# GpSimd share of the layer-3 low-part splits: nonzero tile counts and a separate product buffer

A Trainium2 kernel in raw Bass, reviewed for correctness before it was run.

## The reference

~~~python
import numpy as np
import jax
import jax.numpy as jnp
def _softmax(x, axis=-1):
    return jax.nn.softmax(x, axis=axis)
def _gelu(x):
    return jax.nn.gelu(x, approximate=True)
def _silu(x):
    return jax.nn.silu(x)
def _sigmoid(x):
    return jax.nn.sigmoid(x)
def _layernorm(x, axis=-1, eps=1e-5):
    m = jnp.mean(x, axis=axis, keepdims=True)
    v = jnp.var(x, axis=axis, keepdims=True)
    return (x - m) / jnp.sqrt(v + eps)
def _scatter_add(tgt, idx, src, axis=0):
    return tgt.at[idx].add(src)
def _segment_sum(src, seg, n):
    return jax.ops.segment_sum(src, seg, n)
kernel_name = 'mk_adj_preln_d4_adj_256_60f615'
def setup_inputs(seed: int = 0):
    np.random.seed(seed)
    _w = jnp.asarray
    def _rec_inputs():
        import jax
        import jax.numpy as jnp
        _gk = jax.random.key(seed)
        x = -0.0005207 + 1.001 * jax.random.normal(jax.random.fold_in(_gk, 1), (3327, 256), jnp.float32)
        _w = (1.0 + jnp.arange(3327, dtype=jnp.float32)) ** -0.5
        _w = _w / _w.mean()
        _pij = jnp.clip(0.00240457 * _w[:, None] * _w[None, :], 0.0, 1.0)
        _a = jax.random.uniform(jax.random.fold_in(_gk, 2), (3327, 3327)) < _pij
        _a = jnp.logical_or(_a, jnp.eye(3327, dtype=bool))
        _af = _a.astype(jnp.float32)
        _af = _af * jax.random.uniform(jax.random.fold_in(_gk, 3), (3327, 3327), jnp.float32, 0.05, 1)
        adj = _af
        return x, adj
    x, adj = _rec_inputs()
    def _L0_gnn_setup():
        import jax, jax.numpy as jnp
        import numpy as np
        N, F, OUT = (8192, 256, 256)
        key = jax.random.key(seed)
        k1, k2, k3, k4 = jax.random.split(key, 4)
        features = jax.random.normal(k1, (N, F), dtype=jnp.float32)
        adj = jax.random.uniform(k2, (N, N), dtype=jnp.float32)
        gain = float(np.sqrt(2.0))
        b_n = gain * np.sqrt(6.0 / (F + F))
        neigh_W = jax.random.uniform(k3, (F, F), dtype=jnp.float32, minval=-b_n, maxval=b_n)
        b_l = gain * np.sqrt(6.0 / (2 * F + OUT))
        lin_W = jax.random.uniform(k4, (OUT, 2 * F), dtype=jnp.float32, minval=-b_l, maxval=b_l)
        return {'features': features, 'adj': adj, 'neigh_W': neigh_W, 'lin_W': lin_W}
    _L0_gnn_all = _L0_gnn_setup()
    _L0_gnn_in = {k: v for k, v in _L0_gnn_all.items() if k in ('neigh_W', 'lin_W', )}
    del _L0_gnn_all
    def _L1_gnn_setup():
        import jax, jax.numpy as jnp
        import numpy as np
        N = 6144
        HID = 256
        T = 700
        DENSITY = 0.05
        key = jax.random.key(seed)
        k1, k2, k3, k4, k5, k6 = jax.random.split(key, 6)
        h = jax.random.normal(k1, (N, HID), dtype=jnp.float32)
        a = jax.random.uniform(k2, (N, N), dtype=jnp.float32)
        mask = jax.random.uniform(k3, (N, N)) < DENSITY
        adj = jnp.where(mask, a, 0.0)
        simlar = jax.random.normal(k4, (N, N), dtype=jnp.float32)
        s = 1.0 / np.sqrt(HID)
        W_proj = jax.random.uniform(k5, (HID, HID), minval=-s, maxval=s, dtype=jnp.float32)
        b_proj = jnp.zeros((HID,), dtype=jnp.float32)
        W_gcn = jax.random.uniform(k6, (HID, HID), minval=-s, maxval=s, dtype=jnp.float32)
        b_gcn = jnp.zeros((HID,), dtype=jnp.float32)
        return {'h': h, 'adj': adj, 'simlar': simlar, 'W_proj': W_proj, 'b_proj': b_proj, 'W_gcn': W_gcn, 'b_gcn': b_gcn}
    _L1_gnn_all = _L1_gnn_setup()
    _L1_gnn_in = {k: v for k, v in _L1_gnn_all.items() if k in ('W_proj', 'b_proj', 'W_gcn', 'b_gcn', )}
    del _L1_gnn_all
    def _L2_gnn_setup():
        import jax, jax.numpy as jnp
        import numpy as np
        N = 20000
        D = 256
        F = 256
        K = F // 8
        key = jax.random.key(seed)
        k1, k2, k3, k4, k5 = jax.random.split(key, 5)
        h = jax.random.normal(k1, (N, D), dtype=jnp.float32)
        adj = jax.random.uniform(k2, (N, N), dtype=jnp.float32)
        W1 = jax.random.normal(k3, (D, K), dtype=jnp.float32) * 0.05
        W2 = jax.random.normal(k4, (K, D, F), dtype=jnp.float32) * 0.05
        b = jax.random.normal(k5, (K, F), dtype=jnp.float32) * 0.05
        return {'h': h, 'adj': adj, 'W1': W1, 'W2': W2, 'b': b}
    _L2_gnn_all = _L2_gnn_setup()
    _L2_gnn_in = {k: v for k, v in _L2_gnn_all.items() if k in ('W1', 'W2', 'b', )}
    del _L2_gnn_all
    def _L3_gnn_setup():
        import jax, jax.numpy as jnp
        import numpy as np
        N = 8192
        EMB = 256
        EDGE_P = 0.004
        LN_EPS = 1e-05
        def _layernorm(h, g, b):
            mu = jnp.mean(h, axis=-1, keepdims=True)
            var = jnp.mean(jnp.square(h - mu), axis=-1, keepdims=True)
            return (h - mu) * jax.lax.rsqrt(var + LN_EPS) * g + b
        key = jax.random.key(seed)
        ks = jax.random.split(key, 10)
        x = jax.random.normal(ks[0], (N, EMB), dtype=jnp.float32)
        adj = (jax.random.uniform(ks[1], (N, N)) < EDGE_P).astype(jnp.float32)
        adj = jnp.fill_diagonal(adj, 1.0, inplace=False)
        s = 1.0 / np.sqrt(EMB)
        W1 = jax.random.normal(ks[2], (EMB, EMB), dtype=jnp.float32) * s
        b1 = jax.random.normal(ks[3], (EMB,), dtype=jnp.float32) * s
        W2 = jax.random.normal(ks[4], (EMB, EMB), dtype=jnp.float32) * s
        b2 = jax.random.normal(ks[5], (EMB,), dtype=jnp.float32) * s
        W3 = jax.random.normal(ks[6], (EMB, EMB), dtype=jnp.float32) * s
        b3 = jax.random.normal(ks[7], (EMB,), dtype=jnp.float32) * s
        ones = jnp.ones((EMB,), jnp.float32)
        zeros = jnp.zeros((EMB,), jnp.float32)
        return {'x': x, 'adj': adj, 'W1': W1, 'b1': b1, 'W2': W2, 'b2': b2, 'W3': W3, 'b3': b3, 'g1': ones, 'be1': zeros, 'g2': ones, 'be2': zeros, 'g3': ones, 'be3': zeros}
    _L3_gnn_all = _L3_gnn_setup()
    _L3_gnn_in = {k: v for k, v in _L3_gnn_all.items() if k in ('W1', 'b1', 'W2', 'b2', 'W3', 'b3', 'g1', 'be1', 'g2', 'be2', 'g3', 'be3', )}
    del _L3_gnn_all
    return {
        "x": x,
        "adj": adj,
        "L0_gnn_neigh_W": _L0_gnn_in["neigh_W"],
        "L0_gnn_lin_W": _L0_gnn_in["lin_W"],
        "L1_gnn_W_proj": _L1_gnn_in["W_proj"],
        "L1_gnn_b_proj": _L1_gnn_in["b_proj"],
        "L1_gnn_W_gcn": _L1_gnn_in["W_gcn"],
        "L1_gnn_b_gcn": _L1_gnn_in["b_gcn"],
        "L2_gnn_W1": _L2_gnn_in["W1"],
        "L2_gnn_W2": _L2_gnn_in["W2"],
        "L2_gnn_b": _L2_gnn_in["b"],
        "L3_gnn_W1": _L3_gnn_in["W1"],
        "L3_gnn_b1": _L3_gnn_in["b1"],
        "L3_gnn_W2": _L3_gnn_in["W2"],
        "L3_gnn_b2": _L3_gnn_in["b2"],
        "L3_gnn_W3": _L3_gnn_in["W3"],
        "L3_gnn_b3": _L3_gnn_in["b3"],
        "L3_gnn_g1": _L3_gnn_in["g1"],
        "L3_gnn_be1": _L3_gnn_in["be1"],
        "L3_gnn_g2": _L3_gnn_in["g2"],
        "L3_gnn_be2": _L3_gnn_in["be2"],
        "L3_gnn_g3": _L3_gnn_in["g3"],
        "L3_gnn_be3": _L3_gnn_in["be3"],
    }
def reference(x, adj, L0_gnn_neigh_W, L0_gnn_lin_W, L1_gnn_W_proj, L1_gnn_b_proj, L1_gnn_W_gcn, L1_gnn_b_gcn, L2_gnn_W1, L2_gnn_W2, L2_gnn_b, L3_gnn_W1, L3_gnn_b1, L3_gnn_W2, L3_gnn_b2, L3_gnn_W3, L3_gnn_b3, L3_gnn_g1, L3_gnn_be1, L3_gnn_g2, L3_gnn_be2, L3_gnn_g3, L3_gnn_be3):
    import jax
    import jax.numpy as jnp
    def _L0_gnn_ref(features, adj, neigh_W, lin_W):
        import jax, jax.numpy as jnp
        import numpy as np
        N, F, OUT = (8192, 256, 256)
        h = features @ neigh_W.T
        deg = adj.sum(axis=1, keepdims=True) + 1.0
        h = adj @ h / deg
        z = jnp.concatenate([features, h], axis=-1) @ lin_W.T
        return z
    def _L1_gnn_ref(h, adj, simlar, W_proj, b_proj, W_gcn, b_gcn):
        import jax, jax.numpy as jnp
        import numpy as np
        N = 6144
        HID = 256
        T = 700
        DENSITY = 0.05
        sim = jnp.tanh(adj * simlar)
        filt = sim * (adj > 0).astype(sim.dtype)
        vals, idx = jax.lax.top_k(filt, T)
        nnz = jnp.sum(filt != 0, axis=1)
        keep = jnp.arange(T)[None, :] < nnz[:, None]
        rows = jnp.arange(filt.shape[0])[:, None]
        new_adj = jnp.zeros_like(filt).at[rows, idx].set(jnp.where(keep, vals, 0.0))
        h2 = jnp.tanh(h @ W_proj + b_proj)
        feat = jax.nn.relu(new_adj @ (h2 @ W_gcn) + b_gcn)
        return feat
    def _L2_gnn_ref(h, adj, W1, W2, b):
        import jax, jax.numpy as jnp
        import numpy as np
        N = 20000
        D = 256
        F = 256
        K = F // 8
        node = h @ W1
        hw = jnp.einsum('nc,kcf->nkf', h, W2)
        x = jnp.einsum('nk,nkf->nf', node, hw)
        x = adj @ x
        x = x + node @ b
        return jax.nn.relu(x)
    def _L3_gnn_ref(x, adj, W1, b1, W2, b2, W3, b3, g1, be1, g2, be2, g3, be3):
        import jax, jax.numpy as jnp
        import numpy as np
        N = 8192
        EMB = 256
        EDGE_P = 0.004
        LN_EPS = 1e-05
        def _layernorm(h, g, b):
            mu = jnp.mean(h, axis=-1, keepdims=True)
            var = jnp.mean(jnp.square(h - mu), axis=-1, keepdims=True)
            return (h - mu) * jax.lax.rsqrt(var + LN_EPS) * g + b
        dinv = jnp.sum(adj, axis=-1) ** (-0.5)
        A = adj * dinv[:, None] * dinv[None, :]
        h1 = x @ W1 + b1
        n1 = _layernorm(jax.nn.relu(A @ h1) + h1, g1, be1)
        h2 = n1 @ W2 + b2
        n2 = _layernorm(jax.nn.relu(A @ h2) + n1, g2, be2)
        h3 = n2 @ W3 + b3
        n3 = _layernorm(jax.nn.relu(A @ h3) + n2, g3, be3)
        return n3
    h = jnp.maximum(_layernorm(x, axis=-1), 0.0)
    x = x + _L0_gnn_ref(h, adj, L0_gnn_neigh_W, L0_gnn_lin_W)
    h = jnp.maximum(_layernorm(x, axis=-1), 0.0)
    x = x + _L1_gnn_ref(h, adj, adj, L1_gnn_W_proj, L1_gnn_b_proj, L1_gnn_W_gcn, L1_gnn_b_gcn)
    h = jnp.maximum(_layernorm(x, axis=-1), 0.0)
    x = x + _L2_gnn_ref(h, adj, L2_gnn_W1, L2_gnn_W2, L2_gnn_b)
    h = jnp.maximum(_layernorm(x, axis=-1), 0.0)
    x = x + _L3_gnn_ref(h, adj, L3_gnn_W1, L3_gnn_b1, L3_gnn_W2, L3_gnn_b2, L3_gnn_W3, L3_gnn_b3, L3_gnn_g1, L3_gnn_be1, L3_gnn_g2, L3_gnn_be2, L3_gnn_g3, L3_gnn_be3)
    return x
_drawn_inputs = setup_inputs
def setup_inputs(seed=0):
    import zlib
    import numpy as np
    out = dict(_drawn_inputs(seed))
    spreads = {'L1_gnn_b_proj': (0.0, 0.1),
     'L1_gnn_b_gcn': (0.0, 0.1),
     'L3_gnn_g1': (1.0, 0.2),
     'L3_gnn_be1': (0.0, 0.34),
     'L3_gnn_g2': (1.0, 0.2),
     'L3_gnn_be2': (0.0, 0.371),
     'L3_gnn_g3': (1.0, 0.2),
     'L3_gnn_be3': (0.0, 0.435)}
    factors = {'L3_gnn_b1': 3.032, 'L3_gnn_b2': 7.935, 'L3_gnn_b3': 7.334}
    for name, (base, spread) in spreads.items():
        noise = np.random.default_rng([zlib.crc32(name.encode()), seed]).standard_normal(out[name].shape)
        drawn = base * np.exp(spread * noise) if base else spread * noise
        out[name] = jnp.asarray(drawn.astype(out[name].dtype))
    for name, factor in factors.items():
        out[name] = (out[name] * factor).astype(out[name].dtype)
    return out
~~~

## The kernel before

This version passed the check below.

Parts that the change does not touch are left out, as marked.

~~~python
from contextlib import ExitStack
import concourse.bass as bass
from concourse import mybir
F32 = mybir.dt.float32
F32R = mybir.dt.float32r
BF16 = mybir.dt.bfloat16
I32 = mybir.dt.int32
ALU = mybir.AluOpType
ACT = mybir.ActivationFunctionType
AX = mybir.AxisListType
P = 128
N = 3327
T = (N + P - 1) // P
NP = T * P
F = 256
C = F // P
HB = T // 2
K = 32
TOP = 700
NBITS = 31
ONE = 4
HC = 2 * F + ONE
EPS = 1e-5
LAYER0, LAYER1, LAYER2, LAYER3A, LAYER3B, LAYER3C = range(6)
PRIME = 2
RAW_PRIME = 4
AHEAD = 6
TAIL = AHEAD + (T - 2 - AHEAD) % 4
EIN_PRIME = 2 * T
# ... lines 30 to 32 left out
        self.t = 2 * u + s
    def next(self):
        return Tile(self.u, 1) if self.s == 0 else Tile(self.u + 1, 0)
    def prev(self):
        return Tile(self.u, 0) if self.s == 1 else Tile(self.u - 1, 1)
    def before(self, t):
        return not isinstance(self.t, int) or self.t < t
LAST = Tile(T // 2 - 1, 1)
def tiles(eng, step, tail=2, pairs=1, before_tail=None):
    step(Tile(0, 0))
    step(Tile(0, 1))
    with eng.Fori(0, (T - tail - 2) // (2 * pairs)) as v:
        for i in range(pairs):
            step(Tile(pairs * v + 1 + i, 0))
            step(Tile(pairs * v + 1 + i, 1))
    if before_tail:
        before_tail()
    for t in range(T - tail, T):
        step(Tile(t // 2, t % 2) if t < T - 1 else LAST)
def beyond(value):
    return not isinstance(value, int) or value > 0
def column(buf, t):
    return buf[:, t:t + 1] if isinstance(t, int) else buf[:, bass.ds(t, 1)]
def build(nc, x, adjn, adjb, adjf, neigh_w, lin_wt, w_proj, b_proj, w_gcn, b_gcn, e_w1, e_w2, e_b, w1, b1, w2, b2, w3, b3,
          g1, be1, g2, be2, g3, be3, out):
    with ExitStack() as ctx:
        def sb(name, shape, dt=F32):
            return ctx.enter_context(nc.sbuf_tensor(name, shape, dt))
        def sem(name):
            return ctx.enter_context(nc.semaphore(name))
        base = -(-nc.sbuf_base // 32) * 32
        X = sb("X", [P, T, F])
        H = sb("H", [P, T, HC], F32R)
        h_at = base + T * F * 4
        hn_at = h_at + T * HC * 4
        r_at = hn_at + T * F * 4
        HN = sb("HN", [P, T, F])
        R = sb("R", [P, T, F])
        ring_at = r_at + T * F * 4
        half = HB * P
        RAW = sb("RAW", [P, 2, half])
        HI = sb("HI", [P, 2, half], F32R)
        LO = sb("LO", [P, 2, half], F32R)
        def at(name, shape, dt, offset):
            return nc.alloc_sbuf_tensor_at(name, shape, dt, offset=offset)
        NZ = at("NZ", [P, 2, half], BF16, r_at)
        RAWX = at("RAWX", [P, 2, half], F32, r_at + 4 * half)
        ACC = at("ACC", [P, T, F], F32, r_at)
        hi_at = ring_at + 8 * half
        EW = at("EW", [P, 2, C, 2 * F], F32, hi_at)
        EHI, ELO = ([at(f"E{part}{s}", [P, C, 2 * F], F32R, hi_at + 8 * F * C * (2 + 2 * s + i)) for s in range(2)]
                    for i, part in enumerate(("HI", "LO")))
        FROW = at("FROW", [P, NP], F32, h_at)
        FVAL = at("FVAL", [P, NP], F32, h_at + 4 * NP)
        FTMP = at("FTMP", [P, NP], F32, h_at + 8 * NP)
        FKEEP = at("FKEEP", [P, NP], F32, h_at + 12 * NP)
        early_at = -(-nc.sbuf_base // 32) * 32
        W = sb("W", [P, C, 2 * F])
        H2 = sb("H2", [P, F])
        H2HI = sb("H2HI", [P, F], F32R)
        H2LO = sb("H2LO", [P, F], F32R)
        WLO = sb("WLO", [P, C, 2 * F], F32R)
        EN = sb("EN", [P, C, K])
        ENHI = sb("ENHI", [P, C, K], F32R)
        ENLO = sb("ENLO", [P, C, K], F32R)
        SPARE = sb("SPARE", [P, half - (C * 2 * F + 3 * C * K)])
        RAWY = at("RAWY", [P, half], F32, early_at)
        RAWZ = at("RAWZ", [P, half], F32, early_at + 4 * (C * 2 * F + 3 * F))
        WHI = sb("WHI", [P, C, 2 * F], F32R)
        WONE = sb("WONE", [P, C, F])
        WONE_CUT = (WHI[:, 0, :].rearrange("p (a f) -> p a f", a=C), WHI[:, 1, :].rearrange("p (a f) -> p a f", a=C))
        BIAS = sb("BIAS", [P, F])
        GAIN = sb("GAIN", [P, F])
        SHIFT = sb("SHIFT", [P, F])
        BPC = sb("BPC", [P, C])
        NB = sb("NB", [P, F])
        CROSS = sb("CROSS", [P, F])
        SUM = sb("SUM", [P, F])
        SUM2 = sb("SUM2", [P, F])
        CMAX = sb("CMAX", [P, 1])
        CALL = sb("CALL", [P, 1])
        FLAG = sb("FLAG", [P, 1], I32)
        BITS = sb("BITS", [P, NBITS], I32)
        VBITS = sb("VBITS", [P, 1], I32)
        CAND = sb("CAND", [P, 1], I32)
        TAKE = sb("TAKE", [P, 1], I32)
        FCNT = sb("FCNT", [P, 1])
        ROOM = sb("ROOM", [P, 1])
        Y = sb("Y", [P, F])
        ROW = sb("ROW", [P, F])
        HTHI = sb("HTHI", [P, F], F32R)
        HTLO = sb("HTLO", [P, F], F32R)
        NODE = sb("NODE", [P, T, K])
        NST = sb("NST", [P, P])
        NTT = sb("NTT", [P, P])
        IDN = sb("IDN", [P, P])
        ONEB = sb("ONEB", [P, 2], BF16)
        DEG = sb("DEG", [P, T])
        CNT = sb("CNT", [P, T])
        PAD = sb("PAD", [P, T])
        DINV = sb("DINV", [P, T])
        RDEG = sb("RDEG", [P, 1])
        HALF = sb("HALF", [P, T])
        MINUS = sb("MINUS", [P, 1])
        EPSC = sb("EPSC", [P, 1])
        IDLE = sb("IDLE", [P, 2])
        ST = sb("ST", [P, 6])
        ST0 = sb("ST0", [P, 2, 6])
        MV = sb("MV", [P, 2])
        MV0 = sb("MV0", [P, 2, 2])
        NM0 = sb("NM0", [P, T])
        VE = sb("VE", [P, T])
        RSTD = sb("RSTD", [P, T])
        NMR = sb("NMR", [P, T])
        NM = sb("NM", [P, 1])
        bank = [ctx.enter_context(nc.psum_tensor(f"bank{i}", [P, 512], F32)) for i in range(8)]
        pacc = bank[0:2]
        pt = bank[2]
        pd = bank[3]
        pcnt = bank[4:6]
        pcross = bank[6:8]
        pnode = bank[6]
        pturn = bank[4:6]
        pein = bank[4:8]
        prow = [bank[2], bank[4]]
        pden = [bank[3], bank[5]]
        x_in = [sem("x_in0"), sem("x_in1")]
        const_in, w0_in, par_in = sem("const_in"), sem("w0_in"), sem("par_in")
        nb_set, pool_set, ones_set, ident_set = sem("nb_set"), sem("pool_set"), sem("ones_set"), sem("ident_set")
        wc_done, wc_kept, w_hi, w_lo = sem("wc_done"), sem("wc_kept"), sem("w_hi"), sem("w_lo")
        st0_done, mv0_done, ve0_done, nm0_done, rstd0_done, nmr0_done = (
            sem("st0_done"), sem("mv0_done"), sem("ve0_done"), sem("nm0_done"), sem("rstd0_done"), sem("nmr0_done"))
        row0_ready, rt0_done, hthi0, htlo0, dense0_done, h0_hi, h0_lo, x0_added = (
            sem("row0_ready"), sem("rt0_done"), sem("hthi0"), sem("htlo0"), sem("dense0_done"), sem("h0_hi"),
            sem("h0_lo"), sem("x0_added"))
        raw_in = [sem(f"raw_in{i}") for i in range(4)]
        hi_ready, lo_ready, hi_used, lo_used = sem("hi_ready"), sem("lo_ready"), sem("hi_used"), sem("lo_used")
        nz_ready, nz_used = sem("nz_ready"), sem("nz_used")
        sq_ready, th_ready = sem("sq_ready"), sem("th_ready")
        cross_ready, sum_ready, sum2_ready, y_ready = (
            sem("cross_ready"), sem("sum_ready"), sem("sum2_ready"), sem("y_ready"))
        deg_kept, deg1_kept, rdeg_kept, cnt_kept = sem("deg_kept"), sem("deg1_kept"), sem("rdeg_kept"), sem("cnt_kept")
        st_done, mv_done, ve_done, rstd_done, nm_done, nmr_done = (
            sem("st_done"), sem("mv_done"), sem("ve_done"), sem("rstd_done"), sem("nm_done"), sem("nmr_done"))
        z_ready, zg_ready = sem("z_ready"), sem("zg_ready")
        row_ready, row_kept = sem("row_ready"), sem("row_kept")
        rt_done, hthi_ready, htlo_ready = sem("rt_done"), sem("hthi_ready"), sem("htlo_ready")
        ht_kept, crossb_ready = sem("ht_kept"), sem("crossb_ready")
        cmax_done, call_done, flag_done, bits_set = sem("cmax_done"), sem("call_done"), sem("flag_done"), sem("bits_set")
        frow_in, fsq_done, fval_done, fbit_done, fkeep_done, fturned, fout_ready, fout_done, frow_again = (
            sem("frow_in"), sem("fsq_done"), sem("fval_done"), sem("fbit_done"), sem("fkeep_done"), sem("fturned"),
            sem("fout_ready"), sem("fout_done"), sem("frow_again"))
        proj_done, tanh_done, h2hi_ready, h2lo_ready = (
            sem("proj_done"), sem("tanh_done"), sem("h2hi_ready"), sem("h2lo_ready"))
        dense_done, dense_kept = sem("dense_done"), sem("dense_kept")
        nst_ready, nt_done, ntt_ready = sem("nst_ready"), sem("nt_done"), sem("ntt_ready")
        dinv_pad, dinv_done = sem("dinv_pad"), sem("dinv_done")
        split_hi, split_lo, split_lo_pool, prod_ready = sem("split_hi"), sem("split_lo"), sem("split_lo_pool"), sem("prod_ready")
        ew_in = [sem("ew_in0"), sem("ew_in1")]
        ehi_ready, elo_ready = sem("ehi_ready"), sem("elo_ready")
        ein_done, ein_added = sem("ein_done"), sem("ein_added")
        out_ready, out_done = sem("out_ready"), sem("out_done")
        block = ctx.enter_context(nc.Block())
        def past(p, phases):
            return T * len([q for q in phases if q < p])
        ALL = range(6)
        DENSE = (LAYER0, LAYER1, LAYER2, LAYER3A, LAYER3B)
        L3 = (LAYER3A, LAYER3B, LAYER3C)
        E_GROUPS = K // 2
        POOL_FIRST, POOL_SECOND = 0, 0
        FBLOCKS = -(-T // 4)
        def raw_of(p, k, q):
            if k.s == 0:
                return RAW[:, q, :]
            return RAWX[:, q, :] if p <= LAYER1 else (RAWY, RAWZ)[q][:, :]
        def raw_landed(p, k):
            return 16 * (T // 2 * p + k.u + 1)
        def main_of(p, s):
            return pacc[s][:, 0:F]
        def cross_of(p, s):
            return pcross[s][:, 0:F] if p == LAYER0 else pacc[s][:, F:2 * F]
        def hi_of(j):
            return H[:, j, 0:F]
        def lo_of(j):
            return H[:, j, F + ONE:HC]
        def cuts_before(p):
            return 0 if p == LAYER1 else T * p
        FIRST_CUTS = 5
        def by_pool(p):
            if p == LAYER1:
                return list(range(7))
            return [*range(POOL_FIRST), *range(HB, HB + POOL_SECOND)] if p in L3 else []
        def low_parts(p, j):
            pool = j in by_pool(p)
            before = sum(len(by_pool(q)) for q in range(p))
            same = len([i for i in range(j + 1) if (i in by_pool(p)) == pool])
            return (split_lo_pool, before + same) if pool else (split_lo, cuts_before(p) - before + same)
        def cut_source(p):
            return {LAYER1: HN, LAYER2: ACC, LAYER3A: R, LAYER3B: HN, LAYER3C: HN}[p]
        OVERLAP = (LAYER1, LAYER3A, LAYER3B, LAYER3C)
        def weight(w, k=None):
            return WONE[:, :, :] if k is None else W[:, :, k * F:(k + 1) * F], w.rearrange("(a p) f -> p a f", p=P)
        def spread(buf, v):
            return buf[:, :], v.rearrange("(a f) -> a f", a=1).to_broadcast([P, F])
        loads_of = {
            LAYER0: [weight(w_proj, 0), weight(w_gcn, 1)],
            LAYER1: [spread(BIAS, b_gcn)],
            LAYER2: [weight(w1), spread(BIAS, b1)],
            LAYER3A: [weight(w2), spread(BIAS, b2), spread(GAIN, g1), spread(SHIFT, be1)],
            LAYER3B: [weight(w3), spread(BIAS, b3), spread(GAIN, g2), spread(SHIFT, be2)],
            LAYER3C: [spread(GAIN, g3), spread(SHIFT, be3)],
        }
        def par_count(p):
            return 16 * sum(len(loads_of[q]) for q in range(p + 1))
        @block.sync
        def _(sp):
            def load(p, k, source):
                for q in range(2):
                    n = 2 * T * p + 2 * k.t + q
                    sp.wait_ge(lo_ready, n + 1)
                    sp.dma_start(raw_of(p, k, q), source[k.t, :, q * half:(q + 1) * half]).then_inc(
                        raw_in[2 * k.s + q], 16)
            def load_all(p, source, first=0):
                with sp.Fori(first, T // 2) as u:
                    load(p, Tile(u, 0), source)
                    load(p, Tile(u, 1), source)
            sp.dma_start(R[:, T - 4:T - 2, :], neigh_w.rearrange("(a p) f -> p a f", p=P)).then_inc(w0_in, 16)
            sp.dma_start(R[:, T - 2:T, :], lin_wt[F:2 * F, :].rearrange("(a p) f -> p a f", p=P)).then_inc(w0_in, 16)
            sp.dma_start(W[:, :, F:2 * F], lin_wt[0:F, :].rearrange("(a p) f -> p a f", p=P)).then_inc(w0_in, 16)
            xs = x.rearrange("p (t f) -> p t f", t=T)
            sp.dma_start(X[:, 0:AHEAD, :], xs[:, 0:AHEAD, :]).then_inc(x_in[0], 16)
            sp.dma_start(X[:, AHEAD:T, :], xs[:, AHEAD:T, :]).then_inc(x_in[1], 16)
            load(LAYER0, Tile(0, 0), adjb)
            sp.dma_start(EN[:, :, :], e_w1.rearrange("(a p) k -> p a k", p=P)).then_inc(const_in, 16)
            sp.dma_start(BPC[:, :], b_proj).then_inc(const_in, 16)
            sp.wait_ge(nb_set, 1)
            sp.dma_start(NB[0:K, :], e_b).then_inc(const_in, 16)
            load(LAYER0, Tile(0, 1), adjb)
            load_all(LAYER0, adjb, 1)
            load(LAYER1, Tile(0, 0), adjb)
            load(LAYER1, Tile(0, 1), adjb)
            sp.wait_ge(flag_done, 1)
            flag = sp.value_load(FLAG[0:1, 0:1], min_val=0, max_val=1)
            with sp.If(flag):
                sp.wait_ge(lo_used, PRIME + 2 * T)
                with sp.Fori(0, T) as t:
                    sp.wait_ge(fout_done, 16 * (t + 1))
                    sp.dma_start(FROW[:, :], adjn[t]).then_inc(frow_in, 16)
                    sp.wait_ge(fout_ready, FBLOCKS * (t + 1))
                    sp.dma_start(adjf[t], FTMP[:, :]).then_inc(fout_done, 16)
                sp.wait_ge(fout_done, 16 * (T + 1))
                for s in range(2):
                    for q in range(2):
                        sp.wait_ge(raw_in[2 * s + q], raw_landed(LAYER1, Tile(0, s)))
                        sp.dma_start(raw_of(LAYER1, Tile(0, s), q), adjf[s, :, q * half:(q + 1) * half]).then_inc(
                            frow_again, 16)
                load_all(LAYER1, adjf, 1)
            with sp.Else():
                load_all(LAYER1, adjb, 1)
            sp.wait_ge(lo_ready, RAW_PRIME + 2 * T * LAYER2 - 1)
            sp.wait_ge(hi_used, PRIME + 2 * T * LAYER2 - 1)
            sp.dma_start(EW[:, 0, :, :], e_w2[0]).then_inc(ew_in[0], 16)
            sp.wait_ge(lo_ready, RAW_PRIME + 2 * T * LAYER2)
            sp.wait_ge(hi_used, PRIME + 2 * T * LAYER2)
            sp.dma_start(EW[:, 1, :, :], e_w2[1]).then_inc(ew_in[1], 16)
            with sp.Fori(1, E_GROUPS // 2) as g:
                for s in range(2):
                    sp.wait_ge(elo_ready, 2 * g + s - 1)
                    sp.dma_start(EW[:, s, :, :], e_w2[2 * g + s]).then_inc(ew_in[s], 16)
            sp.wait_ge(dense_done, T * LAYER2)
            for p in (LAYER2, LAYER3A, LAYER3B, LAYER3C):
                load_all(p, adjb)
        @block.gpsimd
        def _(pool):
            nc.gpsimd.memset(NB[:, :], 0.0).then_inc(nb_set, 1)
            nc.gpsimd.memset(IDN[:, :], 0.0).then_inc(ident_set, 1)
            nc.gpsimd.memset(PAD[:, :], 0.0).then_inc(ident_set, 1)
            nc.gpsimd.memset(HALF[:, :], -0.5).then_inc(pool_set, 1)
            nc.gpsimd.memset(NST[:, :], 0.0).then_inc(pool_set, 1)
            nc.gpsimd.memset(MINUS[:, :], -1.0).then_inc(pool_set, 1)
            nc.gpsimd.memset(EPSC[:, :], EPS).then_inc(pool_set, 1)
            pool.wait_ge(ident_set, 2)
            nc.gpsimd.affine_select(out=IDN[:, :], in_=IDN[:, :], compare_op=ALU.not_equal, fill=1.0, base=0,
                                    pattern=[[-1, P]], channel_multiplier=1).then_inc(ident_set, 1)
            nc.gpsimd.affine_select(out=PAD[:, :], in_=PAD[:, :], compare_op=ALU.is_gt, fill=1.0, base=N,
                                    pattern=[[-P, T]], channel_multiplier=-1).then_inc(ident_set, 1)
            for b in range(NBITS):
                nc.gpsimd.memset(BITS[:, b:b + 1], 1 << (NBITS - 1 - b)).then_inc(bits_set, 1)
            pool.wait_ge(pool_set, 4)
            def norm0(k):
                pool.wait_ge(mv0_done, k.t + 1)
                nc.gpsimd.tensor_tensor(column(VE, k.t), MV0[:, k.s, 1:2], EPSC[:, :], ALU.add).then_inc(ve0_done, 1)
                nc.gpsimd.tensor_tensor(column(NM0, k.t), MV0[:, k.s, 0:1], MINUS[:, :], ALU.mult).then_inc(nm0_done, 1)
                pool.wait_ge(ve0_done, k.t + 1)
                nc.gpsimd.tensor_tensor(column(RSTD, k.t), column(VE, k.t), HALF[:, 0:1], ALU.pow).then_inc(rstd0_done, 1)
                pool.wait_ge(rstd0_done, k.t + 1)
                pool.wait_ge(nm0_done, k.t + 1)
                nc.gpsimd.tensor_tensor(column(NMR, k.t), column(NM0, k.t), column(RSTD, k.t), ALU.mult).then_inc(
                    nmr0_done, 1)
            tiles(pool, norm0, TAIL, 2)
            for p in ALL:
                def norm(k):
                    n = T * p + k.t
                    after = p + 1 if p + 1 in L3 else None
                    if after and k is LAST:
                        for j in by_pool(after):
                            src = cut_source(after)
                            pool.wait_ge(split_hi, cuts_before(after) + j + 1)
                            nc.gpsimd.tensor_tensor(lo_of(j).bitcast(F32), src[:, j, :], DINV[:, j:j + 1].to_broadcast([P, F]),
                                                    ALU.mult).then_inc(prod_ready, 1)
                            pool.wait_ge(prod_ready, low_parts(after, j)[1] - len(by_pool(LAYER1)))
                            nc.gpsimd.tensor_tensor(lo_of(j), lo_of(j).bitcast(F32), hi_of(j).bitcast(F32), ALU.subtract).then_inc(
                                split_lo_pool, 1)
                    if p == LAYER0 and k is LAST:
                        pool.wait_ge(cmax_done, 1)
                        nc.gpsimd.partition_all_reduce(CALL[:, :], CMAX[:, :], P, bass.bass_isa.ReduceOp.max).then_inc(
                            call_done, 1)
                        for j in by_pool(LAYER1):
                            pool.wait_ge(split_hi, j + 1)
                            nc.gpsimd.tensor_tensor(lo_of(j), HN[:, j, :], hi_of(j).bitcast(F32), ALU.subtract).then_inc(
                                split_lo_pool, 1)
                    if p == LAYER1 and isinstance(k.t, int) and k.t == 1:
                        pool.wait_ge(deg_kept, T)
                        pool.wait_ge(ident_set, 4)
                        nc.gpsimd.tensor_tensor(DEG[:, :], DEG[:, :], PAD[:, :], ALU.add).then_inc(dinv_pad, 1)
                        pool.wait_ge(dinv_pad, 1)
                        nc.gpsimd.tensor_tensor(DINV[:, :], DEG[:, :], HALF[:, :], ALU.pow).then_inc(dinv_done, 1)
                    if p == LAYER1:
                        pool.wait_ge(par_in, par_count(p))
                        pool.wait_ge(cross_ready, n + 1)
                        nc.gpsimd.tensor_tensor(CROSS[:, :], CROSS[:, :], BIAS[:, :], ALU.add).then_inc(crossb_ready, 1)
                    pool.wait_ge(mv_done, n + 1)
                    nc.gpsimd.tensor_tensor(VE[:, 0:1], MV[:, 1:2], EPSC[:, :], ALU.add).then_inc(ve_done, 1)
                    pool.wait_ge(ve_done, n + 1)
                    if beyond(n):
                        pool.wait_ge(row_ready, n)
                    nc.gpsimd.tensor_tensor(RSTD[:, 0:1], VE[:, 0:1], HALF[:, 0:1], ALU.pow).then_inc(rstd_done, 1)
                    pool.wait_ge(rstd_done, n + 1)
                    nc.gpsimd.tensor_tensor(NM[:, :], MV[:, 0:1], MINUS[:, :], ALU.mult).then_inc(nm_done, 1)
                    pool.wait_ge(nm_done, n + 1)
                    nc.gpsimd.tensor_tensor(NMR[:, 0:1], NM[:, :], RSTD[:, 0:1], ALU.mult).then_inc(nmr_done, 1)
                    if p == LAYER1:
                        pool.wait_ge(htlo_ready, n + 1)
                        nc.gpsimd.tensor_tensor(HN[:, k.t, :], HTHI[:, :].bitcast(F32), HTLO[:, :].bitcast(F32),
                                                ALU.add).then_inc(ht_kept, 1)
                tiles(pool, norm)
        @block.scalar
        def _(act):
            act.sem_inc(lo_ready, RAW_PRIME)
            act.sem_inc(hi_used, PRIME)
            act.sem_inc(lo_used, PRIME)
            act.sem_inc(nz_used, PRIME)
            act.sem_inc(fout_done, 16)
            act.sem_inc(ein_done, EIN_PRIME)
            act.sem_inc(ein_added, EIN_PRIME)
            def squashed(p, k, q):
                if p == LAYER1:
                    raw = raw_of(p, k, q)
                    act.wait_ge(sq_ready, 2 * k.t + q + 1)
                    nc.scalar.activation(raw, raw, ACT.Tanh).then_inc(th_ready, 1)
            def hi(p, k, q):
                n = 2 * T * p + 2 * k.t + q
                if p == LAYER1:
                    act.wait_ge(th_ready, 2 * k.t + q + 1)
                else:
                    act.wait_ge(raw_in[2 * k.s + q], raw_landed(p, k))
                act.wait_ge(hi_used, n + 1)
                act.wait_ge(lo_ready, n + 3)
                nc.scalar.activation(HI[:, q, :], raw_of(p, k, q), ACT.Copy).then_inc(hi_ready, 1)
            def cross(p, k):
                n = T * p + k.t
                act.wait_ge(lo_used, PRIME + 2 * (n + 1))
                if beyond(n):
                    act.wait_ge(sum_ready, n)
                nc.scalar.activation(CROSS[:, :], cross_of(p, k.s), ACT.Copy).then_inc(cross_ready, 1)
            def row(p, k):
                n = T * p + k.t
                if p < LAYER3A:
                    act.wait_ge(nmr_done, n + 1)
                    if beyond(n):
                        act.wait_ge(rt_done, n)
                    nc.scalar.activation(ROW[:, :], X[:, k.t, :], ACT.Relu, bias=NMR[:, 0:1],
                                         scale=RSTD[:, 0:1]).then_inc(row_ready, 1)
                elif p < LAYER3C:
                    act.wait_ge(row_ready, n + 1)
                    nc.scalar.activation(R[:, k.t, :], ROW[:, :], ACT.Copy).then_inc(row_kept, 1)
            def turned(p, k):
                n = T * p + k.t
                if p == LAYER3C:
                    return
                act.wait_ge(rt_done, n + 1)
                if beyond(n):
                    act.wait_ge(dense_done, n)
                if p == LAYER1 and beyond(k.t):
                    act.wait_ge(ht_kept, k.t)
                nc.scalar.activation(HTHI[:, :], pt[:, 0:F], ACT.Copy).then_inc(hthi_ready, 1)
            def dense_1(p, k):
                n = T * p + k.t
                if p == LAYER0:
                    act.wait_ge(proj_done, k.t + 1)
                    for a in range(C):
                        nc.scalar.activation(H2[:, a * P:(a + 1) * P], pd[:, a * P:(a + 1) * P], ACT.Tanh,
# ... lines 435 to 449 left out
            def cut_h(p, j):
                act.wait_ge(lo_used, PRIME + 2 * T * p - (j < HB))
                src = cut_source(p)
                if p == LAYER2:
                    act.wait_ge(ein_added, EIN_PRIME + 2 * T * (E_GROUPS - 1) + min(2 * j + 3, 2 * T))
# ... lines 455 to 457 left out
                if p in L3:
                    nc.scalar.activation(hi_of(j), src[:, j, :], ACT.Copy, scale=DINV[:, j:j + 1]).then_inc(split_hi, 1)
                else:
                    nc.scalar.activation(hi_of(j), src[:, j, :], ACT.Copy).then_inc(split_hi, 1)
            def cut_some(p, j0, j1):
                for j in range(j0, j1):
                    cut_h(p, j)
            def params(p):
# ... lines 466 to 468 left out
                else:
                    act.wait_ge(row_ready, T * p)
                    act.wait_ge(dense_done, past(p, DENSE))
                    act.wait_ge(dense_kept, past(p, DENSE))
                for dst, src in loads_of[p]:
                    act.dma_start(dst, src).then_inc(par_in, 16)
            def weights_hi(p):
                if p not in (LAYER1, LAYER3C):
# ... lines 477 to 496 left out
            def keep0(k):
                act.wait_ge(dense0_done, k.t + 1)
                nc.scalar.activation(hi_of(k.t), pden[k.s][:, 0:F], ACT.Copy).then_inc(h0_hi, 1)
            def step0(k):
                if k.before(T - 1):
# ... lines 502 to 531 left out
            for p in ALL:
                def into_layer2():
                    def cut_turned(j0, j1):
                        for j in range(j0, j1):
                            act.wait_ge(ht_kept, j + 1)
                            act.wait_ge(lo_used, PRIME + 2 * T * LAYER2 - (j < HB))
                            nc.scalar.activation(hi_of(j), HN[:, j, :], ACT.Copy).then_inc(split_hi, 1)
                    def cut_e(g, s):
                        act.wait_ge(ew_in[s], 16 * (g + 1))
# ... lines 541 to 646 left out
        def _(dve):
# ... lines 648 to 661 left out
            def lo(p, k, q):
# ... lines 663 to 665 left out
                nc.vector.tensor_tensor(LO[:, q, :], raw_of(p, k, q), HI[:, q, :].bitcast(F32),
                                        ALU.subtract).then_inc(lo_ready, 1)
            def sums(p, k):
                n, t = T * p + k.t, k.t
# ... lines 670 to 688 left out
                else:
                    nc.vector.tensor_scalar(SUM2[:, :], SUM[:, :], 0.0, column(DINV, t), ALU.max,
                                            ALU.mult).then_inc(sum2_ready, 1)
                    dve.wait_ge(sum2_ready, past(p, L3) + t + 1)
# ... lines 693 to 705 left out
            def scaled(p, k):
# ... lines 707 to 710 left out
                dve.wait_ge(rstd_done, n + 1)
                nc.vector.tensor_scalar(SUM2[:, :], Y[:, :], MV[:, 0:1], RSTD[:, 0:1], ALU.subtract,
                                        ALU.mult).then_inc(z_ready, 1)
                dve.wait_ge(z_ready, m + 1)
# ... lines 715 to 725 left out
            def turned(p, k):
                if p == LAYER3C:
                    return
                dve.wait_ge(hthi_ready, T * p + k.t + 1)
                nc.vector.tensor_tensor(HTLO[:, :], pt[:, 0:F], HTHI[:, :].bitcast(F32), ALU.subtract).then_inc(
                    htlo_ready, 1)
            def dense(p, k):
                if p == LAYER0:
                    dve.wait_ge(h2hi_ready, k.t + 1)
                    nc.vector.tensor_tensor(H2LO[:, :], H2[:, :], H2HI[:, :].bitcast(F32), ALU.subtract).then_inc(
                        h2lo_ready, 1)
                if p in (LAYER2, LAYER3A, LAYER3B):
# ... lines 738 to 745 left out
            def cut_h(p, j):
                src = cut_source(p)
                dve.wait_ge(split_hi, cuts_before(p) + j + 1)
                if p in L3:
                    nc.vector.scalar_tensor_tensor(out=lo_of(j), in0=src[:, j, :], scalar=DINV[:, j:j + 1],
                                                   in1=hi_of(j).bitcast(F32), op0=ALU.mult,
                                                   op1=ALU.subtract).then_inc(split_lo, 1)
                else:
                    nc.vector.tensor_tensor(lo_of(j), src[:, j, :], hi_of(j).bitcast(F32), ALU.subtract).then_inc(
                        split_lo, 1)
            def cut_some(p, j0, j1):
# ... lines 757 to 760 left out
            def weights_lo(p):
                if p in (LAYER0, LAYER2, LAYER3A, LAYER3B):
                    cuts[0] += 1
                    dve.wait_ge(w_hi, cuts[0])
                    whole, high, low = (W, WHI[:, :, :], WLO) if p == LAYER0 else (WONE, *WONE_CUT)
                    nc.vector.tensor_tensor(low[:, :, :], whole[:, :, :], high.bitcast(F32), ALU.subtract).then_inc(w_lo, 1)
                dve.wait_ge(par_in, par_count(p))
            hthi, htlo = [HTHI, H2HI], [HTLO, H2LO]
# ... lines 769 to 779 left out
            def turned0(k):
# ... lines 781 to 783 left out
                nc.vector.tensor_tensor(htlo[k.s][:, :], prow[k.s][:, 0:F], hthi[k.s][:, :].bitcast(F32),
                                        ALU.subtract).then_inc(htlo0, 1)
            def keep0(k):
                dve.wait_ge(h0_hi, k.t + 1)
                nc.vector.tensor_tensor(lo_of(k.t), pden[k.s][:, 0:F], hi_of(k.t).bitcast(F32), ALU.subtract).then_inc(
                    h0_lo, 1)
                dve.wait_ge(row0_ready, k.t + 1)
# ... lines 791 to 804 left out
            dve.wait_ge(w_hi, 1)
            nc.vector.tensor_tensor(WLO[:, :, :], W[:, :, :], WHI[:, :, :].bitcast(F32), ALU.subtract).then_inc(w_lo, 1)
            turned0(first)
            tiles(dve, step0, TAIL, 2)
# ... lines 809 to 812 left out
            dve.wait_ge(w_hi, 2)
            nc.vector.tensor_tensor(ENLO[:, :, :], EN[:, :, :], ENHI[:, :, :].bitcast(F32), ALU.subtract).then_inc(w_lo, 1)
            weights_lo(LAYER0)
            def general():
# ... lines 817 to 872 left out
            for p in ALL:
                early = p <= LAYER1
                def into_layer2():
                    def cut_turned(j):
                        dve.wait_ge(split_hi, T + j + 1)
                        nc.vector.tensor_tensor(lo_of(j), HN[:, j, :], hi_of(j).bitcast(F32), ALU.subtract).then_inc(
                            split_lo, 1)
                    def cut_e(i, s):
                        dve.wait_ge(ehi_ready, i + 1)
                        nc.vector.tensor_tensor(ELO[s][:, :, :], EW[:, s, :, :], EHI[s][:, :, :].bitcast(F32),
                                                ALU.subtract).then_inc(elo_ready, 1)
                    def add(i, t, k):
                        if isinstance(i, int) and i + k == 0:
# ... lines 886 to 1005 left out
        def _(pe):
# ... lines 1007 to 1012 left out
            def part(p, k, q, low, between={}, blocks=(0, HB)):
# ... lines 1014 to 1019 left out
                if not low:
                    pe.wait_ge(hi_ready, n + 1)
                    for j in range(*blocks):
# ... lines 1023 to 1028 left out
                        if p == LAYER0:
                            nc.tensor.matmul(pacc[s][:, 0:F + 2], lhs, H[:, b, 0:F + 2], start=begin,
                                             stop=end and j == HB - 1)
                            mm = nc.tensor.matmul(pcross[s][:, 0:F], lhs, lo_of(b), start=begin,
                                                  stop=end and j == HB - 1)
                        else:
# ... lines 1035 to 1054 left out
            TURN_AT, DENSE_AT = 6, 11
# ... lines 1056 to 1142 left out
            for p in ALL:
                if p == LAYER2:
                    def group(i, s, between={}):
                        pe.wait_ge(elo_ready, i + 1)
                        for t in range(T):
# ... lines 1148 to 1152 left out
                            pe.wait_ge(ein_added, done + min(2 * last + 3, 2 * T))
                            left = (H[:, t, 0:F], lo_of(t))
                            cut_product(pein[t % 4][:, :], lambda l, a: left[l][:, a * P:(a + 1) * P],
                                        lambda r, a: (EHI, ELO)[r][s][:, a, :]).then_inc(ein_done, 1)
# ... lines 1157 to 1208 left out
def kernel(**inputs):
# ... lines 1210 to 1235 left out
    for name, array in arrays.items():
        array = np.ascontiguousarray(array)
        feed[f"in_{name}"] = array
        args[name] = nc.dram_tensor(f"in_{name}", array.shape, mybir.dt.from_np(array.dtype), kind="ExternalInput").ap()
    out = nc.dram_tensor("out", (T, P, F), F32, kind="ExternalOutput").ap()
    adjf = nc.dram_tensor("adj_top", (T, P, NP), F32, kind="Internal").ap()
# ... lines 1242 to 1245 left out
~~~

## The change

The change gives GpSimd part of the work of splitting the scaled activations into high and low F32R parts before each layer-3 pass. GpSimd takes the first three blocks of the first half and the first two of the second half, and the vector engine keeps the rest. The scaled product now goes to an F32 scratch buffer, `PROD`, instead of being written through a bitcast view of the F32R tensor `H`. The low part is then written once, already as F32R.

~~~diff
--- before.py
+++ after.py
@@ -119,8 +119,9 @@
         FCNT = sb("FCNT", [P, 1])
         ROOM = sb("ROOM", [P, 1])
         Y = sb("Y", [P, F])
         ROW = sb("ROW", [P, F])
+        PROD = sb("PROD", [P, F])
         HTHI = sb("HTHI", [P, F], F32R)
         HTLO = sb("HTLO", [P, F], F32R)
         NODE = sb("NODE", [P, T, K])
         NST = sb("NST", [P, P])
@@ -198,9 +199,9 @@
         ALL = range(6)
         DENSE = (LAYER0, LAYER1, LAYER2, LAYER3A, LAYER3B)
         L3 = (LAYER3A, LAYER3B, LAYER3C)
         E_GROUPS = K // 2
-        POOL_FIRST, POOL_SECOND = 0, 0
+        POOL_FIRST, POOL_SECOND = 3, 2
         FBLOCKS = -(-T // 4)
         def raw_of(p, k, q):
             if k.s == 0:
                 return RAW[:, q, :]
@@ -337,12 +338,12 @@
                     if after and k is LAST:
                         for j in by_pool(after):
                             src = cut_source(after)
                             pool.wait_ge(split_hi, cuts_before(after) + j + 1)
-                            nc.gpsimd.tensor_tensor(lo_of(j).bitcast(F32), src[:, j, :], DINV[:, j:j + 1].to_broadcast([P, F]),
+                            nc.gpsimd.tensor_tensor(PROD[:, :], src[:, j, :], DINV[:, j:j + 1].to_broadcast([P, F]),
                                                     ALU.mult).then_inc(prod_ready, 1)
                             pool.wait_ge(prod_ready, low_parts(after, j)[1] - len(by_pool(LAYER1)))
-                            nc.gpsimd.tensor_tensor(lo_of(j), lo_of(j).bitcast(F32), hi_of(j).bitcast(F32), ALU.subtract).then_inc(
+                            nc.gpsimd.tensor_tensor(lo_of(j), PROD[:, :], hi_of(j).bitcast(F32), ALU.subtract).then_inc(
                                 split_lo_pool, 1)
                     if p == LAYER0 and k is LAST:
                         pool.wait_ge(cmax_done, 1)
                         nc.gpsimd.partition_all_reduce(CALL[:, :], CMAX[:, :], P, bass.bass_isa.ReduceOp.max).then_inc(
~~~

## The check

The check is the build for the chip, then a run in the instruction-level simulator with its race detector on. The run must end, and the outputs must be finite and agree with the reference within bounds. The ways it can end:

A. it passes
B. a data race: two accesses to the same memory (SBUF, PSUM or DRAM) that nothing orders, a PSUM bank conflict among them
C. a semaphore race: a wait that different increments can meet, or an increment or clear that is not ordered with a wait and can change what the wait sees
D. deadlock or hang: instructions wait on each other for ever, whether the build finds the cycle, the simulator stops, or the run times out
E. NaN or inf turns up in an output or on the way
F. wrong values: finite, but they differ from the reference by more than the check allows
G. a read of memory that was never written or still holds another tile's data, or an access out of bounds
H. the build refuses the kernel: no space, an operand or instruction that the hardware rules do not allow, or a check of the builder such as low-precision accumulation
I. the chip stops the program with an error

## The review, before the run

With `POOL_FIRST, POOL_SECOND = 0, 0` the layer-3 branch in `norm` emitted nothing. It now runs three times, at the last tile of LAYER2, LAYER3A and LAYER3B. T is 26 and HB is 13, so `by_pool(p)` is [0, 1, 2, 13, 14].

**Semaphore counts.**
- For LAYER3A, `low_parts` has `before` = 7 from LAYER1, so the pool targets are 8 to 12. LAYER3B gives 13 to 17 and LAYER3C gives 18 to 22.
- The `prod_ready` waits subtract 7, giving 1–5, 6–10 and 11–15. There is one increment per product, so they match.
- - `split_lo` targets start at 3T−6, 4T−11 and 5T−16. These match the vector engine skipping the pool's blocks. The skip sits in elided code, but LAYER1 already needs it for its seven pool blocks.
- `prod_ready` and `split_lo_pool` each have one incrementing engine, so their waits are unambiguous.

**Inputs of the pool operations.**
- `hi_of(j)` is written by ScalarE and covered by `pool.wait_ge(split_hi, cuts_before(after) + j + 1)`.
- `src[:, j, :]` was read by ScalarE before that increment, so its producer is ordered as well.
- `DINV` is written by GpSimd in LAYER1. ScalarE already uses it as `scale` before the signal, and many waited pool operations lie between.
- Later overwrites of `R` or `HN` follow PE work on the whole block set, which needs these low parts. They therefore come after the pool reads.

**Output.** The old readers of `lo_of(j)` are drained by ScalarE's `act.wait_ge(lo_used, PRIME + 2 * T * p - (j < HB))` before `split_hi`. PE should wait on the new value through `low_parts`, as it does for LAYER1.

**PROD, the least trusted place.**
- Product to subtraction is a read after write on one engine and is covered by the `prod_ready` wait.
- Subtraction j to product j+1 is a write after read on the same buffer. The pool does not wait on `split_lo_pool`, and ScalarE's next `split_hi` does not depend on it. Only GpSimd program order separates the two.
- Both operations use the same partitions. The Trainium skill's GPSIMD Engine Reference says each core takes instruction N+1 only after finishing its share of N. It names the hazard as reading what another core wrote, which is not this case.
- A detector that demands a semaphore for every same-engine pair would report it here. One that accepts in-order reads would not.
- Across layers, the buffer is ordered by many intervening waits.

**Deadlock.**
- The pool now waits for fifteen cuts of the next layer before normalising the last tile.
- If ScalarE needed `nmr_done` or `row_ready` of that tile before cut 15, the engines would block each other.
- - LAYER1 already requires seven cuts at this point, so cuts continue ahead of the last row. The elided step code does not show whether they reach j = 14.
- Cuts 13 and 14 need the final `lo_used`, which ScalarE's `cross` of that tile also needs. No dependency on pool statistics is visible.

**Space.**
- With 32-byte rounding, the listed tensors total 211,488 bytes per partition before the change and 212,512 after.
- The Trainium skill's SBUF page puts the usable size at about 208 KiB, or 212,992 bytes. That leaves 480 bytes less `nc.sbuf_base`. It is tight but should fit.
- `PROD` follows every address-aliased region, so the `at(...)` offsets do not move.

**Types and numerics.**
- `PROD` is F32 and the subtraction has the same form as LAYER1's pool split: F32 inputs with an F32R output.
- The broadcast `DINV` column is a plain zero-step input.
- GpSimd touches no PSUM here.
- Product then subtraction matches the vector engine's `scalar_tensor_tensor` up to fp32 rounding. `PROD` is fully written before it is read.

The counts, inputs and outputs close. What remains is the treatment of a same-engine write after read, and the hidden ScalarE order. In-order execution on each GpSimd core makes the first safe on the machine, so passing is slightly favoured.

Chances: A 46%, B 36%, C 1%, D 7%, E 1%, F 2%, G 1%, H 5%, I 1%.

Forecast: A.

## The result

The version failed with a data race.

~~~text
RaceCondition: Single-core race (core 0)
WRITE(PROD) without proper synchronization with prior op READ(PROD) which is Pool instruction #523, but this WRITE is only synchronized with Pool instructions through #522.
Prior Instruction I-991 :  PL TensorTensor wait:S[prod_ready]>=1 out=[dt.float32r@H_set+260:[[13416, 128], [1, 256]]] in=[dt.float32@PROD_set:[[256, 128], [1, 256]], dt.float32@H_set:[[13416, 128], [1, 256]]] op=AluOpType.subtract  update:S[split_lo_pool]++1
Current Instruction I-993 :  PL TensorTensor wait:S[split_hi]>=80 out=[dt.float32@PROD_set:[[256, 128], [1, 256]]] in=[dt.float32@R_set+256:[[6656, 128], [1, 256]], dt.float32@DINV_set+1:[[26, 128], [0, 256]]] op=AluOpType.mult  update:S[prod_ready]++1
~~~

## The repair

A later version passed the same check. Against the failing version:

~~~diff
--- before.py
+++ after.py
@@ -114,19 +114,18 @@
         FLAG = sb("FLAG", [P, 1], I32)
         BITS = sb("BITS", [P, NBITS], I32)
         VBITS = sb("VBITS", [P, 1], I32)
         CAND = sb("CAND", [P, 1], I32)
         TAKE = sb("TAKE", [P, 1], I32)
         FCNT = sb("FCNT", [P, 1])
         ROOM = sb("ROOM", [P, 1])
         Y = sb("Y", [P, F])
         ROW = sb("ROW", [P, F])
-        PROD = sb("PROD", [P, F])
         HTHI = sb("HTHI", [P, F], F32R)
         HTLO = sb("HTLO", [P, F], F32R)
         NODE = sb("NODE", [P, T, K])
         NST = sb("NST", [P, P])
         NTT = sb("NTT", [P, P])
         IDN = sb("IDN", [P, P])
         ONEB = sb("ONEB", [P, 2], BF16)
         DEG = sb("DEG", [P, T])
         CNT = sb("CNT", [P, T])
@@ -182,31 +181,30 @@
         cmax_done, call_done, flag_done, bits_set = sem("cmax_done"), sem("call_done"), sem("flag_done"), sem("bits_set")
         frow_in, fsq_done, fval_done, fbit_done, fkeep_done, fturned, fout_ready, fout_done, frow_again = (
             sem("frow_in"), sem("fsq_done"), sem("fval_done"), sem("fbit_done"), sem("fkeep_done"), sem("fturned"),
             sem("fout_ready"), sem("fout_done"), sem("frow_again"))
         proj_done, tanh_done, h2hi_ready, h2lo_ready = (
             sem("proj_done"), sem("tanh_done"), sem("h2hi_ready"), sem("h2lo_ready"))
         dense_done, dense_kept = sem("dense_done"), sem("dense_kept")
         nst_ready, nt_done, ntt_ready = sem("nst_ready"), sem("nt_done"), sem("ntt_ready")
         dinv_pad, dinv_done = sem("dinv_pad"), sem("dinv_done")
-        split_hi, split_lo, split_lo_pool, prod_ready = sem("split_hi"), sem("split_lo"), sem("split_lo_pool"), sem("prod_ready")
+        split_hi, split_lo, split_lo_pool = sem("split_hi"), sem("split_lo"), sem("split_lo_pool")
         ew_in = [sem("ew_in0"), sem("ew_in1")]
         ehi_ready, elo_ready = sem("ehi_ready"), sem("elo_ready")
         ein_done, ein_added = sem("ein_done"), sem("ein_added")
         out_ready, out_done = sem("out_ready"), sem("out_done")
         block = ctx.enter_context(nc.Block())
         def past(p, phases):
             return T * len([q for q in phases if q < p])
         ALL = range(6)
         DENSE = (LAYER0, LAYER1, LAYER2, LAYER3A, LAYER3B)
         L3 = (LAYER3A, LAYER3B, LAYER3C)
         E_GROUPS = K // 2
-        POOL_FIRST, POOL_SECOND = 3, 2
         FBLOCKS = -(-T // 4)
         def raw_of(p, k, q):
             if k.s == 0:
                 return RAW[:, q, :]
             return RAWX[:, q, :] if p <= LAYER1 else (RAWY, RAWZ)[q][:, :]
         def raw_landed(p, k):
             return 16 * (T // 2 * p + k.u + 1)
         def main_of(p, s):
             return pacc[s][:, 0:F]
@@ -214,21 +212,19 @@
             return pcross[s][:, 0:F] if p == LAYER0 else pacc[s][:, F:2 * F]
         def hi_of(j):
             return H[:, j, 0:F]
         def lo_of(j):
             return H[:, j, F + ONE:HC]
         def cuts_before(p):
             return 0 if p == LAYER1 else T * p
         FIRST_CUTS = 5
         def by_pool(p):
-            if p == LAYER1:
-                return list(range(7))
-            return [*range(POOL_FIRST), *range(HB, HB + POOL_SECOND)] if p in L3 else []
+            return list(range(7)) if p == LAYER1 else []
         def low_parts(p, j):
             pool = j in by_pool(p)
             before = sum(len(by_pool(q)) for q in range(p))
             same = len([i for i in range(j + 1) if (i in by_pool(p)) == pool])
             return (split_lo_pool, before + same) if pool else (split_lo, cuts_before(p) - before + same)
         def cut_source(p):
             return {LAYER1: HN, LAYER2: ACC, LAYER3A: R, LAYER3B: HN, LAYER3C: HN}[p]
         OVERLAP = (LAYER1, LAYER3A, LAYER3B, LAYER3C)
         def weight(w, k=None):
@@ -328,28 +324,18 @@
                 nc.gpsimd.tensor_tensor(column(RSTD, k.t), column(VE, k.t), HALF[:, 0:1], ALU.pow).then_inc(rstd0_done, 1)
                 pool.wait_ge(rstd0_done, k.t + 1)
                 pool.wait_ge(nm0_done, k.t + 1)
                 nc.gpsimd.tensor_tensor(column(NMR, k.t), column(NM0, k.t), column(RSTD, k.t), ALU.mult).then_inc(
                     nmr0_done, 1)
             tiles(pool, norm0, TAIL, 2)
             for p in ALL:
                 def norm(k):
                     n = T * p + k.t
-                    after = p + 1 if p + 1 in L3 else None
-                    if after and k is LAST:
-                        for j in by_pool(after):
-                            src = cut_source(after)
-                            pool.wait_ge(split_hi, cuts_before(after) + j + 1)
-                            nc.gpsimd.tensor_tensor(PROD[:, :], src[:, j, :], DINV[:, j:j + 1].to_broadcast([P, F]),
-                                                    ALU.mult).then_inc(prod_ready, 1)
-                            pool.wait_ge(prod_ready, low_parts(after, j)[1] - len(by_pool(LAYER1)))
-                            nc.gpsimd.tensor_tensor(lo_of(j), PROD[:, :], hi_of(j).bitcast(F32), ALU.subtract).then_inc(
-                                split_lo_pool, 1)
                     if p == LAYER0 and k is LAST:
                         pool.wait_ge(cmax_done, 1)
                         nc.gpsimd.partition_all_reduce(CALL[:, :], CMAX[:, :], P, bass.bass_isa.ReduceOp.max).then_inc(
                             call_done, 1)
                         for j in by_pool(LAYER1):
                             pool.wait_ge(split_hi, j + 1)
                             nc.gpsimd.tensor_tensor(lo_of(j), HN[:, j, :], hi_of(j).bitcast(F32), ALU.subtract).then_inc(
                                 split_lo_pool, 1)
                     if p == LAYER1 and isinstance(k.t, int) and k.t == 1:
~~~

## Which parts matter

Each of these was run through the same check:

- only the part of the repair at lines 223 to 225 (from `if p == LAYER1:`) of the failing version: passed the check
- only the part of the repair at lines 337 to 346 (from `after = p + 1 if p + 1 in L3 else None`) of the failing version: deadlocked ("DeadlockException: Deadlock detected! / simulate(): machine quiescent with 45 timeline(s) still parked — deadlock: /   core 0 I-1000: parked on DeviceAcquire { device: Engine { engine: Pool, component: WAIT_STAGE }, role: OTHER, parts: DeviceParts { mask: 65535, mode: 0 } }")

## Why

`PROD` is one buffer, and every trip of the loop `for j in by_pool(after):` uses it again. A trip writes it with the product, `nc.gpsimd.tensor_tensor(PROD[:, :], src[:, j, :], ...)`. It then reads it in `nc.gpsimd.tensor_tensor(lo_of(j), PROD[:, :], ...)`. The `prod_ready` wait orders the write before the read within a trip. No semaphore orders the read of one trip before the write of the next.

The message gives the trips.
- The prior instruction waits for `prod_ready` at 1. For LAYER3A and j = 0, `low_parts` gives 7 + 1 = 8, and 8 − 7 = 1. Its output at `H_set+260` is column `F + ONE` = 260 of block 0.
- The current instruction waits for `split_hi` at 80. `cuts_before(LAYER3A)` is 26 × 3 = 78, and j = 1 adds 2. Its inputs at `R_set+256` and `DINV_set+1` are also block 1.

So the product of j = 1 overwrites `PROD` after the subtraction of j = 0, with only GpSimd program order between them. The product's wait is on `split_hi`, which ScalarE raises. ScalarE raises it from `cut_h`, whose printed waits do not include `split_lo_pool`. The detector therefore knows Pool only through #522, while the read is #523. It is consistent that #522 is the j = 0 product, covered by the `prod_ready` wait, but the message does not name it.

The version before did not show this fault. With `POOL_FIRST, POOL_SECOND = 0, 0` the layer-3 lists were empty and the loop body emitted nothing. The change both switched the loop on and moved the product from `lo_of(j)`, a separate place for each j, to one shared buffer.

The repair gives up the GpSimd share. The run of parts decides which line does it: changing only `by_pool` to `return list(range(7)) if p == LAYER1 else []` passed. The loop then has no trips and neither access to `PROD` exists, although `PROD`, `prod_ready` and the loop text remain. This removes the conflicting accesses; it does not order them. Deleting `PROD`, the semaphore, the two constants and the loop is clean-up once that line is changed.

Deleting only the loop deadlocked. `by_pool` still assigned blocks 0, 1, 2, 13 and 14 to GpSimd, and `low_parts` still named `split_lo_pool` at 8 for the first of them. In GpSimd's code order, the increments for those blocks stood at the last tile of LAYER2, after LAYER1's seven. With the loop gone the semaphore stops at 7. The reader of the low parts in LAYER3A comes later and would wait for 8 for ever. GpSimd itself then comes to `pool.wait_ge(mv_done, n + 1)` for LAYER3A; `mv_done` is raised in lines left out, presumably from the results of that pass. The use of `low_parts` by the tensor engine is in lines left out. The one printed entry is a Pool instruction parked for Pool's wait stage, and what held that stage is not shown.

A smaller repair that keeps the offload would be `pool.wait_ge(split_lo_pool, low_parts(after, j)[1] - 1)` before the product. For j = 0 of LAYER3A it asks for 7, and for j = 1 it asks for 8, which is the subtraction of j = 0. For the first product of LAYER3B it asks for 12, the last subtraction of LAYER3A. Not run. The evidence also does not settle whether the rest of the offload, including the wait for fifteen cuts, would have finished, because the run stopped at the race.

## On a chip

Probably only the checker objects. The Trainium skill's GPSIMD Engine Reference says each core starts instruction N+1 when it finishes its share of N, and the hazard it names is a read of partitions that a different core wrote; here both operations cover the same partitions, so each core overwrites only what it has itself read. This is inferred from that page, which reports no measurement of a write after a read.

## The review in hindsight

The review found the cause. It named `PROD` as the place to trust least, wrote "Subtraction j to product j+1 is a write after read on the same buffer", and said that neither `split_lo_pool` nor `split_hi` orders the two. It gave B 36% and then forecast A.

The step that went wrong is "In-order execution on each GpSimd core makes the first safe on the machine, so passing is slightly favoured." The check is a simulator with a race detector, and safety on the machine does not answer what that detector accepts. The review left open whether it accepts program order for a write after a read on one engine, and then let safety on the machine tip the forecast.

The printed code gave a sign, though a weak one, since the wait quoted here is also needed for ScalarE's reads of `RSTD` and `NMR`. `NM` is also a single GpSimd scratch buffer, written and read by GpSimd on every tile. Before it is rewritten, GpSimd executes `pool.wait_ge(row_ready, n)`. Up to LAYER2, ScalarE raises `row_ready` only after `act.wait_ge(nmr_done, n + 1)`, so the earlier read of `NM` is closed by a semaphore chain. LAYER1's own GpSimd split has a separate output and input for each j and needs no such chain. `PROD` had neither.

The counts, types and space in the review agree with the run as far as it went.

## What to carry to other kernels

When a change turns per-iteration storage into one scratch buffer, check the write of the next trip against the read of the last trip, as well as write to read within a trip. This simulator's race detector wants a semaphore chain or an explicit drain for that write after read even when both instructions run in order on GpSimd, so judge the check by its own rule and the chip separately. When taking work away from an engine, change the list that assigns it: removing only the code that does the work left the assignment in place, and the run deadlocked.
